# Prefetch and reordering across the Wo, gate/up and down phases: earlier weight and operand loads, early first down-operand splits, deferred H stores, split last-unit finish

A Trainium2 kernel in Tile, reviewed for correctness before it was run.

## The reference

~~~python
import numpy as np
import jax
import jax.numpy as jnp
def _softmax(x, axis=-1):
    return jax.nn.softmax(x, axis=axis)
def _gelu(x):
    return jax.nn.gelu(x, approximate=True)
def _silu(x):
    return jax.nn.silu(x)
def _sigmoid(x):
    return jax.nn.sigmoid(x)
def _layernorm(x, axis=-1, eps=1e-05):
    m = jnp.mean(x, axis=axis, keepdims=True)
    v = jnp.var(x, axis=axis, keepdims=True)
    return (x - m) / jnp.sqrt(v + eps)
def _scatter_add(tgt, idx, src, axis=0):
    return tgt.at[idx].add(src)
def _segment_sum(src, seg, n):
    return jax.ops.segment_sum(src, seg, n)
kernel_name = 'mk_seq_postln_d1_jaxref_r4_a90ee1'
def setup_inputs(seed: int=0):
    np.random.seed(seed)
    _w = jnp.asarray
    def _L0_attn_setup():
        import jax, jax.numpy as jnp
        import numpy as np
        B, S, DM = (2, 512, 512)
        H, KVH, HD = (16, 4, 128)
        REP = H // KVH
        ROPE_BASE = 10000.0
        EPS = 1e-06
        def _rope_tables(seq_len, dim):
            inv_freq = 1.0 / ROPE_BASE ** (jnp.arange(0, dim, 2, dtype=jnp.float32) / dim)
            t = jnp.arange(seq_len, dtype=jnp.float32)
            freqs = jnp.outer(t, inv_freq)
            emb = jnp.concatenate([freqs, freqs], -1)
            return (jnp.cos(emb), jnp.sin(emb))
        def _rotate_half(x):
            d = x.shape[-1] // 2
            return jnp.concatenate([-x[..., d:], x[..., :d]], axis=-1)
        key = jax.random.key(seed)
        k0, k1, k2, k3, k4 = jax.random.split(key, 5)
        w = lambda k, o, i: jax.random.normal(k, (o, i), jnp.float32) * (1.0 / np.sqrt(i))
        return {'x': jax.random.normal(k0, (B, S, DM), jnp.float32), 'Wq': w(k1, H * HD, DM), 'Wk': w(k2, KVH * HD, DM), 'Wv': w(k3, KVH * HD, DM), 'Wo': w(k4, DM, H * HD)}
    _L0_attn_in = _L0_attn_setup()
    def _L0_ffn_setup():
        import jax, jax.numpy as jnp
        import numpy as np
        HIDDEN = 512
        INTER = 2048
        SCALE = 64.0
        def fwht(x):
            orig_shape = x.shape
            n = orig_shape[-1]
            x = x.reshape(-1, n)
            h = 1
            while h < n:
                x = x.reshape(-1, n // (2 * h), 2, h)
                a, b = (x[:, :, 0, :], x[:, :, 1, :])
                x = jnp.stack([a + b, a - b], axis=2).reshape(-1, n)
                h *= 2
            return (x / jnp.sqrt(jnp.asarray(n, x.dtype))).reshape(orig_shape)
        key = jax.random.key(seed)
        ks = jax.random.split(key, 8)
        inp = jax.random.normal(ks[0], (4, 512, HIDDEN), dtype=jnp.float32)
        SU_ug = jnp.where(jax.random.bernoulli(ks[1], 0.5, (HIDDEN,)), 1.0, -1.0).astype(jnp.float32)
        SU_dp = jnp.where(jax.random.bernoulli(ks[2], 0.5, (INTER,)), 1.0, -1.0).astype(jnp.float32)
        Wscale_ug = jax.random.uniform(ks[3], (2 * INTER,), jnp.float32, 0.5, 1.5)
        Wscale_dp = jax.random.uniform(ks[4], (HIDDEN,), jnp.float32, 0.5, 1.5)
        W_up = jax.random.normal(ks[5], (INTER, HIDDEN), dtype=jnp.float32) * 0.02
        W_gate = jax.random.normal(ks[6], (INTER, HIDDEN), dtype=jnp.float32) * 0.02
        W_down = jax.random.normal(ks[7], (HIDDEN, INTER), dtype=jnp.float32) * 0.02
        return {'input': inp, 'SU_ug': SU_ug, 'SU_dp': SU_dp, 'Wscale_ug': Wscale_ug, 'Wscale_dp': Wscale_dp, 'W_up': W_up, 'W_gate': W_gate, 'W_down': W_down}
    _L0_ffn_in = _L0_ffn_setup()
    _d = {'L0_attn_x': _L0_attn_in['x'], 'L0_attn_Wq': _L0_attn_in['Wq'], 'L0_attn_Wk': _L0_attn_in['Wk'], 'L0_attn_Wv': _L0_attn_in['Wv'], 'L0_attn_Wo': _L0_attn_in['Wo'], 'L0_ffn_SU_ug': _L0_ffn_in['SU_ug'], 'L0_ffn_SU_dp': _L0_ffn_in['SU_dp'], 'L0_ffn_Wscale_ug': _L0_ffn_in['Wscale_ug'], 'L0_ffn_Wscale_dp': _L0_ffn_in['Wscale_dp'], 'L0_ffn_W_up': _L0_ffn_in['W_up'], 'L0_ffn_W_gate': _L0_ffn_in['W_gate'], 'L0_ffn_W_down': _L0_ffn_in['W_down']}
    _x0 = _d['L0_attn_x']
    _d['L0_attn_x'] = jax.random.normal(jax.random.fold_in(jax.random.key(seed), 1), (1, 4096, 512), dtype=_x0.dtype)
    del _x0
    return _d
def reference(L0_attn_x, L0_attn_Wq, L0_attn_Wk, L0_attn_Wv, L0_attn_Wo, L0_ffn_SU_ug, L0_ffn_SU_dp, L0_ffn_Wscale_ug, L0_ffn_Wscale_dp, L0_ffn_W_up, L0_ffn_W_gate, L0_ffn_W_down):
    def _L0_attn_ref(x, Wq, Wk, Wv, Wo):
        import jax, jax.numpy as jnp
        import numpy as np
        B, S, DM = (2, 512, 512)
        H, KVH, HD = (16, 4, 128)
        REP = H // KVH
        ROPE_BASE = 10000.0
        EPS = 1e-06
        def _rope_tables(seq_len, dim):
            inv_freq = 1.0 / ROPE_BASE ** (jnp.arange(0, dim, 2, dtype=jnp.float32) / dim)
            t = jnp.arange(seq_len, dtype=jnp.float32)
            freqs = jnp.outer(t, inv_freq)
            emb = jnp.concatenate([freqs, freqs], -1)
            return (jnp.cos(emb), jnp.sin(emb))
        def _rotate_half(x):
            d = x.shape[-1] // 2
            return jnp.concatenate([-x[..., d:], x[..., :d]], axis=-1)
        bsz, seq_len, _ = x.shape
        q = (x @ Wq.T).reshape(bsz, seq_len, H, HD).transpose(0, 2, 1, 3)
        k = (x @ Wk.T).reshape(bsz, seq_len, KVH, HD).transpose(0, 2, 1, 3)
        v = (x @ Wv.T).reshape(bsz, seq_len, KVH, HD).transpose(0, 2, 1, 3)
        cos, sin = _rope_tables(seq_len, HD)
        cos, sin = (cos[None, None], sin[None, None])
        q = q * cos + _rotate_half(q) * sin
        k = k * cos + _rotate_half(k) * sin
        k = jnp.repeat(k, REP, axis=1)
        v = jnp.repeat(v, REP, axis=1)
        qf = jax.nn.elu(q) + 1.0
        kf = jax.nn.elu(k) + 1.0
        qf_t = qf.transpose(2, 0, 1, 3)
        kf_t = kf.transpose(2, 0, 1, 3)
        v_t = v.transpose(2, 0, 1, 3)
        def step(carry, inp):
            state, z = carry
            q_s, k_s, v_s = inp
            state = state + k_s[..., :, None] * v_s[..., None, :]
            z = z + k_s
            num = jnp.einsum('bhe,bhed->bhd', q_s, state)
            den = jnp.einsum('bhe,bhe->bh', q_s, z)[..., None] + EPS
            return ((state, z), num / den)
        init = (jnp.zeros((bsz, H, HD, HD), x.dtype), jnp.zeros((bsz, H, HD), x.dtype))
        _, out = jax.lax.scan(step, init, (qf_t, kf_t, v_t))
        out = out.transpose(1, 0, 2, 3).reshape(bsz, seq_len, H * HD)
        return out @ Wo.T
    def _L0_ffn_ref(input, SU_ug, SU_dp, Wscale_ug, Wscale_dp, W_up, W_gate, W_down):
        import jax, jax.numpy as jnp
        import numpy as np
        HIDDEN = 512
        INTER = 2048
        SCALE = 64.0
        def fwht(x):
            orig_shape = x.shape
            n = orig_shape[-1]
            x = x.reshape(-1, n)
            h = 1
            while h < n:
                x = x.reshape(-1, n // (2 * h), 2, h)
                a, b = (x[:, :, 0, :], x[:, :, 1, :])
                x = jnp.stack([a + b, a - b], axis=2).reshape(-1, n)
                h *= 2
            return (x / jnp.sqrt(jnp.asarray(n, x.dtype))).reshape(orig_shape)
        n = SU_ug.shape[0]
        x = input.reshape(-1, n)
        x = fwht(x * SU_ug) / SCALE
        x_up = x @ W_up.T * (Wscale_ug[:INTER] * SCALE)
        x_gate = x @ W_gate.T * (Wscale_ug[INTER:] * SCALE)
        x = jax.nn.silu(x_gate) * x_up
        x = fwht(x * SU_dp) / SCALE
        x = x @ W_down.T * (Wscale_dp * SCALE)
        return x.reshape(input.shape)
    x = L0_attn_x
    x = _layernorm(x + _L0_attn_ref(x, L0_attn_Wq, L0_attn_Wk, L0_attn_Wv, L0_attn_Wo), axis=-1)
    x = _layernorm(x + _L0_ffn_ref(x, L0_ffn_SU_ug, L0_ffn_SU_dp, L0_ffn_Wscale_ug, L0_ffn_Wscale_dp, L0_ffn_W_up, L0_ffn_W_gate, L0_ffn_W_down), axis=-1)
    return x
_drawn_inputs = setup_inputs
def setup_inputs(seed=0):
    import zlib
    import numpy as np
    out = dict(_drawn_inputs(seed))
    spreads = {}
    factors = {}
    for name, (base, spread) in spreads.items():
        noise = np.random.default_rng([zlib.crc32(name.encode()), seed]).standard_normal(out[name].shape)
        drawn = base * np.exp(spread * noise) if base else spread * noise
        out[name] = jnp.asarray(drawn.astype(out[name].dtype))
    for name, factor in factors.items():
        out[name] = (out[name] * factor).astype(out[name].dtype)
    return out
~~~

## The kernel before

This version passed the check below.

Parts that the change does not touch are left out, as marked.

~~~python
from contextlib import ExitStack
import numpy as np
import concourse.bass as bass
import concourse.tile as tile
from concourse import mybir
from concourse._compat import with_exitstack
F32 = mybir.dt.float32
F32R = mybir.dt.float32r
I32 = mybir.dt.int32
AF = mybir.ActivationFunctionType
ALU = mybir.AluOpType
AX = mybir.AxisListType
PSUM = bass.MemoryType.PSUM
DRAM = bass.MemoryType.DRAM
NTOK, DM, NH, KVH, HD, INTER = 4096, 512, 16, 4, 128, 2048
TB = 256
NB = NTOK // TB
EPS_DEN = 1e-6
EPS_LN = 1e-5
QA = 5
SA = 1
TAIL = 4
LAG = 1
def rsqrt_small(nc, pool, v, tag):
    n = v.shape[1]
    y = pool.tile([128, n], F32, tag=tag + "y", name=tag + "y")
    a = pool.tile([128, n], F32, tag=tag + "a", name=tag + "a")
# ... lines 28 to 40 left out
):
    nc = tc.nc
    V, S, G, T = nc.vector, nc.scalar, nc.gpsimd, nc.tensor
# ... lines 44 to 51 left out
    cpool = ctx.enter_context(tc.tile_pool(name="cpool", bufs=1))
    wres = ctx.enter_context(tc.tile_pool(name="wres", bufs=28))
    praw = ctx.enter_context(tc.tile_pool(name="praw", bufs=3))
    pout = ctx.enter_context(tc.tile_pool(name="pout", bufs=3))
    dram = ctx.enter_context(tc.tile_pool(name="dram", bufs=1, space=DRAM))
    num_d = [dram.tile([128, KVH, 512], F32, name=f"num_d{t}") for t in range(32)]
    den_d = [dram.tile([KVH, 4, 2, 64], F32, name=f"den_d{t}") for t in range(32)]
    rec_d = [dram.tile([2048], F32, name=f"rec_d{t}") for t in range(32)]
    y_d = [dram.tile([128, DM], F32, name=f"y_d{t}") for t in range(32)]
    xs_d = [dram.tile([128, 2, 1024], F32, name=f"xs_d{b}") for b in range(NB)]
    yq_d = [[dram.tile([128, 2, 512], F32, name=f"yq_d{f}_{k}") for k in range(7)] for f in range(4)]
    was_d = [{k: dram.tile([128, 512], F32, name=f"was_d{p}{k}") for k in ("S1", "S2", "S3", "S4")} for p in range(8)]
    hop_d = [dram.tile([7, 2, 128, 8, 256], F32, name=f"hop_d{f}") for f in range(4)]
    wdop_d = [dram.tile([128, 8, 256], F32, name=f"wdop_d{k}") for k in range(7)]
    idt = cpool.tile([128, 128], F32, name="idt")
    rowm_s = cpool.tile([128, 1], F32, name="rowm_s")
    selr = cpool.tile([128, 4, 4], F32R, name="selr")
    sel32 = cpool.tile([128, 16], F32, name="sel32")
    def load_raw(src):
        raw = praw.tile([128, 512], F32, tag="raw", name="raw")
        dma(raw, src)
        return raw
    def hilo(hi, lo, src, eng=V):
        S.activation(hi, src, AF.Copy)
        eng.tensor_tensor(lo, src, hi.bitcast(F32), ALU.subtract)
    def load_w(src, pool=wres, eng=V, **kw):
        raw = load_raw(src)
        hi, lo = (pool.tile([128, 512], F32R, tag="w", name=n, **kw) for n in ("wh", "wl"))
        hilo(hi, lo, raw, eng)
        return hi, lo
    WO = []
# ... lines 83 to 87 left out
    def recip(b):
        dn = pout.tile([128, 2, 16], F32, tag="dn", name="dn", bufs=2)
# ... lines 90 to 95 left out
    def pre_rb(t, g, pin=False):
        rb = late["p"].tile([128, 512], F32, tag="rb", name="rb", bufs=5)
        dma(rb, rec_d[t][g * 512:(g + 1) * 512].partition_broadcast(128), pin)
        cur[t]["rb"].append(rb)
    def pre(t):
        if t in (12, 16):
            recip(NB - 2 + (t == 16))
        nt = late["p"].tile([128, 16, 128], F32, tag="nt", name="nt", bufs=2)
# ... lines 104 to 111 left out
        if t % 2 == 0:
            cur["yp"] = late["p"].tile([128, 2, DM], F32, tag="yp", name="yp", bufs=3)
        cur[t]["yp"] = cur["yp"]
        dma(cur["yp"][:, t % 2], x_n[t * 128:(t + 1) * 128])
    with ExitStack() as es:
        early = ExitStack()
        pe = early.enter_context(tc.tile_pool(name="ae", bufs=2, side="right"))
        p1 = es.enter_context(tc.tile_pool(name="a1", bufs=1))
        p2 = es.enter_context(tc.tile_pool(name="a2", bufs=2))
        p3 = es.enter_context(tc.tile_pool(name="a3", bufs=3))
        pmm = es.enter_context(tc.tile_pool(name="pmm", bufs=3, space=PSUM))
        psc = es.enter_context(tc.tile_pool(name="psc", bufs=1, space=PSUM))
        pnum = es.enter_context(tc.tile_pool(name="pnum", bufs=2, space=PSUM))
        pden = es.enter_context(tc.tile_pool(name="pden", bufs=1, space=PSUM))
        pst = es.enter_context(tc.tile_pool(name="pst", bufs=1, space=PSUM))
        ones4 = p1.tile([128, 4], F32, name="ones4")
        G.memset(ones4, 1.0)
        neg1 = p1.tile([128, 1], F32, name="neg1")
        G.memset(neg1, -1.0)
        W = {}
# ... lines 132 to 139 left out
        def load_x(n):
            b = n % NB
            hi = pe.tile([128, 4, 256], F32R, tag="xh", name="xh")
            lo = pe.tile([128, 4, 256], F32R, tag="xl", name="xl")
# ... lines 144 to 154 left out
            csb = pe.tile([128, 2, 256], F32, tag="csb", name="csb")
            dma(csb, cs[b])
            blk[n] = dict(xh=hi, xl=lo, csb=csb)
        def proj_v(n):
            s, b = divmod(n, NB)
            B = blk[n]
            ps = pmm.tile([128, 2, 256], F32, tag="mm", name="ps_v")
# ... lines 162 to 169 left out
            v32 = pe.tile([128, 2, 256], F32, tag="v32", name="v32")
            S.activation(v32, ps, AF.Copy)
            vhl = p1.tile([128, 2, 2, 256], F32R, tag="vhl", name="vhl")
# ... lines 173 to 175 left out
            vd = p2.tile([128, 2, 4, 256], F32R, tag="vd", name="vd")
# ... lines 177 to 180 left out
            vs = p1.tile([128, 2, 256], F32, tag="vs", name="vs")
# ... lines 182 to 188 left out
        def rope(ps, csb, f):
            cosb = csb[:, 0:1].to_broadcast([128, 2, 256])
            sinb = csb[:, 1:2].to_broadcast([128, 2, 256])
            sw = pe.tile([128, 2, 256], F32, tag="sw", name="sw", bufs=3)
# ... lines 193 to 197 left out
            x1 = pe.tile([128, 2, 256], F32, tag="x1", name="x1", bufs=3)
# ... lines 199 to 204 left out
        def proj(n, keys):
            B = blk[n]
            ps = pmm.tile([128, 2, 256], F32, tag="mm", name="ps_qk")
# ... lines 208 to 215 left out
        def proj_k(n):
            s, b = divmod(n, NB)
            B = blk[n]
            ps = proj(n, [("k", s, 0), ("k", s, 1)])
            kft = pe.tile([128, 2, 320], F32, tag="kft", name="kft")
# ... lines 221 to 225 left out
            khl = p2.tile([128, 2, 4, 2, 64], F32R, tag="khl", name="khl")
# ... lines 227 to 231 left out
            z = p2.tile([128, 2, 4], F32, tag="z", name="z")
            dz = p2.tile([128, 2, 4], F32, tag="dz", name="dz")
# ... lines 234 to 241 left out
        def nat_k(n):
            B = blk[n]
            kft = B["kft"]
            pt = pst.tile([128, 2, 2, 128], F32, tag="st", name="pt")
# ... lines 246 to 248 left out
            kfn = p1.tile([128, 2, 2, 128], F32, tag="kfn", name="kfn")
# ... lines 250 to 252 left out
        def state(n, g):
            s, b = divmod(n, NB)
            B = blk[n]
            ps = pst.tile([128, 4, 128], F32, tag="st", name="ps_s")
# ... lines 257 to 260 left out
            s32 = p3.tile([128, 4, 128], F32, tag="s32", name="s32")
# ... lines 262 to 270 left out
            sh = p3.tile([128, 4, 128], F32R, tag="sh", name="sh")
            sl = p3.tile([128, 4, 128], F32R, tag="sl", name="sl")
# ... lines 273 to 277 left out
        def proj_q(j):
            n, g, hp = j // 4, j // 2 % 2, j % 2
            s, b = divmod(n, NB)
            B = blk[n]
            ps = proj(n, [("q", s, g, 2 * hp), ("q", s, g, 2 * hp + 1)])
            f = yield from rope(ps, B["csb"], None)
            if hp == 0:
                B["q", g] = tuple(p3.tile([128, 4, 256], F32R, tag=t, name=t, bufs=4) for t in ("qh", "ql"))
# ... lines 286 to 289 left out
        def scores(j):
            n, g, p = slots[j]
            B = blk[n]
            qh, ql = B["q", g]
            pool, tag = (pmm, "mm") if j >= NQ - TAIL and j % 2 else (psc, "sc")
            ps = pool.tile([128, 2, 256], F32, tag=tag, name="ps_sc")
# ... lines 296 to 302 left out
            am = p2.tile([64, 512], F32, tag="am", name="am")
            A = p3.tile([128, 2, 256], F32R, tag="A", name="A", bufs=4)
# ... lines 305 to 315 left out
        def av(n, g, p):
            s, b = divmod(n, NB)
            B = blk[n]
            A = B.pop(("A", g, p))
# ... lines 320 to 322 left out
            if p == 0:
                B["den", g] = pden.tile([4, 256], F32, tag="den", name="ps_den")
            den = B["den", g]
            ps = pnum.tile([128, 2, 256], F32, tag="num", name="ps_num")
            for c2 in range(2):
                c = 2 * p + c2
                t = slice(64 * c, 64 * c + 64)
                ops = [(sh[:, c], qh[:, :, t]), (sh[:, c], ql[:, :, t]), (sl[:, c], qh[:, :, t]),
                       (B["vd"][:, 0, c, gs], A[:, c2]), (B["vd"][:, 1, c, gs], A[:, c2])]
                for i, (l, r) in enumerate(ops):
                    T.matmul(ps[:, c2], l, r, start=i == 0, stop=i == len(ops) - 1)
                T.matmul(den, selr[:, c], A[:, c2], start=c == 0, stop=c == 3)
            gg = 2 * s + g
            num = p3.tile([128, 4, 2, 64], F32, tag="num", name="num")
# ... lines 337 to 339 left out
            if p == 1:
                ds = pout.tile([4, 256], F32, tag="ds", name="ds", bufs=2)
                S.activation(ds, den, AF.Copy, bias=EPS_DEN)
                for j in range(2):
                    dma(den_d[2 * b + j][gg].rearrange("h c q -> c h q"),
                        ds[2 * j:2 * j + 2].rearrange("c (h q) -> c h q", h=4))
        def wcomb(p):
            r = {}
            for it in range(2):
                for kh in range(2):
                    x = wres.tile([128, 2, 2, 128], F32, tag="w", name="wq")
                    dma(x, wug[2 * p + it].rearrange("p (u k m) -> p u k m", u=2, k=4)[:, :, 2 * kh:2 * kh + 2])
                    r[it, kh] = x
            for key, o, a, b, op in (("S3", (0, 0), (0, 0), (1, 0), ALU.subtract), ("S1", (1, 0), (1, 0), (1, 1), ALU.add),
                                     ("S2", (1, 1), (0, 0), (1, 1), ALU.subtract), ("S4", (0, 1), (0, 1), (1, 1), ALU.add)):
                G.tensor_tensor(r[o], r[a], r[b], op)
                dma(was_d[p][key], r[o].rearrange("p u k m -> p (u k m)"))
        N = 2 * NB
        slots = [(n, g, p) for n in range(N) for g in range(2) for p in range(2)]
        NQ = len(slots)
# ... lines 360 to 363 left out
        dma(rowm_s, rowm)
        next(gx, None)
        for g in range(2):
            weights_k(0, g)
# ... lines 368 to 370 left out
        def go(gen):
            if gen is not None:
                next(gen, None)
        def run(gen):
            for _ in gen:
# ... lines 376 to 391 left out
        nsc = SA
        gk = gs1 = gv = None
        for i, (n, g, p) in enumerate(slots):
            nxt = n + 1 < N
# ... lines 396 to 407 left out
            if i == NQ - 3:
                early.close()
                late["s"] = ExitStack()
                late["p"] = late["s"].enter_context(tc.tile_pool(name="cl", bufs=2, side="right", reuse_waits="tile"))
# ... lines 412 to 415 left out
            if sl == (1, 0):
                go(gk)
            gq2 = proj_q(i + QA) if i + QA < NQ else None
            go(gq2)
            if sl == (0, 0):
                gk = proj_k(n + 1) if nxt else None
                go(gk)
                go(gs1)
                gs2 = state(n, 1)
                go(gs2)
            elif sl == (0, 1):
                gv = proj_v(n + 1) if nxt else None
                go(gv)
                go(gk)
                if n + 2 < N:
                    run(load_x(n + 2))
            elif sl == (1, 0):
                if nxt:
                    nat_k(n + 1)
            else:
                gs1 = state(n + 1, 0) if nxt else None
                go(gs1)
            go(gq)
            gsc = []
            while nsc < NQ and nsc <= i + SA + (i >= NQ - TAIL) + (i > NQ - TAIL):
                gsc.append(scores(nsc))
                go(gsc[-1])
                nsc += 1
            go(gq)
            if sl == (0, 0):
                go(gs2)
            elif sl == (0, 1):
                go(gv)
            elif sl == (1, 1):
                go(gs1)
            av(n, g, p)
# ... lines 452 to 455 left out
            gq = gq2
            if sl == (1, 0) and 18 <= n < 26:
                wcomb(n - 18)
            if sl == (1, 1):
                if NB + LAG <= n < N - 2 + LAG:
                    recip(n - NB - LAG)
                blk.pop(n - 1, None)
        pre(1)
    mid = ctx.enter_context(tc.tile_pool(name="mid", bufs=1, reuse_waits="tile"))
    sut = mid.tile([128, 4], F32, name="sut")
    wsc = mid.tile([128, 2, 16], F32, name="wsc")
    had32 = mid.tile([128, 128], F32, name="had32")
    hadr = mid.tile([128, 128], F32R, name="hadr")
    sudp = mid.tile([128, 16], F32, name="sudp")
    wsdp = mid.tile([128, DM], F32, name="wsdp")
    yop = ctx.enter_context(tc.tile_pool(name="yop", bufs=16, reuse_waits="tile"))
    def ytile(shape, dt, name):
        return yop.tile(list(shape), dt, tag="yo", name=name)
    def xtile(shape, dt, name):
        return mid.tile(list(shape), dt, tag="x4", name=name, bufs=2)
    def layer_norm(pool, xs, tag):
        n = len(xs)
        bs = pool.tile([128, n, 6], F32, tag="bs", name="bs")
        mv = pool.tile([128, n, 2], F32, tag="mv", name="mv")
        vv = pool.tile([128, n], F32, tag="vv", name="vv")
        nb = pool.tile([128, n], F32, tag="nb", name="nb")
        for j, x in enumerate(xs):
            V.bn_stats(bs[:, j], x)
            V.bn_aggr(mv[:, j], bs[:, j])
        V.tensor_scalar(vv, mv[:, :, 1], EPS_LN, None, ALU.add)
        rs = rsqrt_small(nc, pool, vv, tag)
        V.scalar_tensor_tensor(nb, mv[:, :, 0], -1.0, rs, ALU.mult, ALU.mult)
        for j, x in enumerate(xs):
            S.activation(x, x, AF.Identity, bias=nb[:, j:j + 1], scale=rs[:, j:j + 1])
    SEQ = ("a", "c", "a", "b", "a", "a", "b")
    WKEY = ("A11", "A12", "S2", "S1", "S3", "A22", "S4")
    YKEY = ("B11", "B21", "T2", "T1", "T3", "T4", "B22")
    def front(i, y2, spool, ptr, phd, alloc):
        f, c = divmod(i, 4)
        d = alloc[1]([128, 2, 4, 128], F32, "fd")
        for e in range(2):
# ... lines 497 to 499 left out
            for k in range(4):
                S.activation(ps[:, k], ps[:, k], AF.Copy, scale=sut[:, k:k + 1])
            hl = alloc[0]([128, 2, 4, 128], F32R, "fhl")
            hilo(hl[:, 0], hl[:, 1], ps)
            yield
            ps = phd([128, 4, 128], "ps_hd")
            T.matmul(ps, hadr, hl[:, 0], start=True, stop=False)
            T.matmul(ps, hadr, hl[:, 1], start=False, stop=True)
            pa = ps.rearrange("p (a b) m -> p a b m", b=2)
            odd = spool.tile([128, 2, 128], F32, tag="odd", name="odd", bufs=1)
            S.activation(odd, pa[:, :, 1], AF.Copy)
            da = d[:, e].rearrange("p (a b) m -> p a b m", b=2)
            V.tensor_tensor(da[:, :, 0], pa[:, :, 0], odd, ALU.add)
            V.tensor_tensor(da[:, :, 1], pa[:, :, 0], odd, ALU.subtract)
            yield
        q = alloc[0]([128, 2, 2, 2, 128], F32, "fq")
        G.tensor_tensor(q[:, 0], d[:, :, 0:2], d[:, :, 2:4], ALU.add)
        G.tensor_tensor(q[:, 1], d[:, :, 0:2], d[:, :, 2:4], ALU.subtract)
        def put(key, x):
            dma(yq_d[f][YKEY.index(key)][:, :, c * 128:(c + 1) * 128], x)
        yield
        put("B11", q[:, 0, 0])
        put("B21", q[:, 1, 0])
        put("B22", q[:, 1, 1])
        put("T3", d[:, 1, 2:4])
        yield
        tt = alloc[1]([128, 3, 2, 128], F32, "ft")
        G.tensor_tensor(tt[:, 0], q[:, 0, 1], q[:, 0, 0], ALU.subtract)
        G.tensor_tensor(tt[:, 1], tt[:, 0], q[:, 1, 1], ALU.subtract)
        G.tensor_tensor(tt[:, 2], tt[:, 1], q[:, 1, 0], ALU.add)
        yield
        put("T1", tt[:, 0])
        put("T2", tt[:, 1])
        put("T4", tt[:, 2])
    def yload(f, s):
        raw = (xtile if f else ytile)([128, 2, 512], F32, "yraw")
        dma(raw, yq_d[f][s])
        return raw
    def ysplit(s, raw):
        hi, lo = (ytile([128, 2, 512], F32R, n) for n in ("yoh", "yol"))
        if YKEY[s] == "T3":
            S.activation(hi, raw, AF.Copy, scale=-2.0)
            V.scalar_tensor_tensor(lo, raw, -2.0, hi.bitcast(F32), ALU.mult, ALU.subtract)
        else:
            hilo(hi, lo, raw)
        return hi, lo
    def step(g, n=1):
        for _ in range(n):
            if g is not None:
                next(g, None)
    YOPS = {}
    RAW, AOP = {}, {}
    def aload(n, s, x):
        p, key = n % 8, WKEY[s]
        if key[0] == "A":
            it, kh = 2 * p + (key[1] == "2"), key[2] == "2"
            dma(x, wug[it].rearrange("p (u k m) -> p u k m", u=2, k=4)[:, :, 2 * kh:2 * kh + 2])
        else:
            dma(x, was_d[p][key].rearrange("p (u k m) -> p u k m", u=2, k=2))
        RAW[n, s] = x
    def asplit(n, s):
        hi, lo = (wres.tile([128, 2, 2, 128], F32R, tag="w", name=x) for x in ("woh", "wol"))
        hilo(hi, lo, RAW.pop((n, s)))
        AOP[n, s] = (hi, lo)
    with ExitStack() as es:
        p2 = es.enter_context(tc.tile_pool(name="c2", bufs=2, reuse_waits="tile"))
        pwo = es.enter_context(tc.tile_pool(name="pwo", bufs=3, space=PSUM, reuse_waits="tile"))
        pfd = es.enter_context(tc.tile_pool(name="pfd", bufs=1, space=PSUM, reuse_waits="tile"))
        pon = es.enter_context(tc.tile_pool(name="pon", bufs=2, space=PSUM, reuse_waits="tile"))
        def norm_o(t, g):
            c = cur[t]
            rb = c["rb"][g].rearrange("p (h n) -> p h n", h=4)
            if g % 2 == 0:
                o32 = pon.tile([128, 4, 128], F32, tag="on", name="ps_on")
                V.tensor_tensor(o32, c["nt"][:, 4 * g:4 * g + 4], rb, ALU.mult)
            else:
                o32 = p2.tile([128, 4, 128], F32, tag="o32", name="o32")
                G.tensor_tensor(o32, c["nt"][:, 4 * g:4 * g + 4], rb, ALU.mult)
            hi, lo = (p2.tile([128, 4, 128], F32R, tag="o", name=n, bufs=8) for n in ("oh", "ol"))
            hilo(hi, lo, o32)
            c[g] = (hi, lo)
        load_wo(NH)
        for h in (NH - 2, NH - 1):
            w = xtile([128, 2, 512], F32R, "wx")
            hilo(w[:, 0], w[:, 1], load_raw(wo[h]))
            WO.append((w[:, 0], w[:, 1]))
        for g in range(KVH):
            norm_o(0, g)
        dma(sut, su_ug)
        dma(wsc, ws_ug)
        V.tensor_scalar(wsc, wsc, float(1.0 / np.sqrt(np.float32(DM))), None, ALU.mult)
        dma(had32, had)
        V.tensor_copy(hadr, had32)
        dma(sudp, su_dp)
        V.tensor_tensor(wsc[:, 0], wsc[:, 0], sudp, ALU.mult)
        dma(wsdp, ws_dp.partition_broadcast(128))
        V.tensor_scalar(wsdp, wsdp, float(1.0 / np.sqrt(np.float32(INTER))), None, ALU.mult)
        def prep_down(qq):
            res = []
            for q in (qq, qq + 4):
                hl = []
                for j in range(2):
                    raw = praw.tile([128, 8, 64], F32, tag="raw", name="draw")
                    dma(raw, wd[q][:, 8 * j:8 * j + 8])
                    x = ytile([128, 2, 8, 64], F32R, "dhl")
                    hilo(x[:, 0], x[:, 1], raw)
                    hl.append(x)
                    yield
                a = ytile([128, 16, 64], F32, "dba")
                for j in range(2):
                    ps = pfd.tile([128, 8, 64], F32, tag="fd", name="ps_fd")
                    T.matmul(ps, hadr, hl[j][:, 0], start=True, stop=False)
                    T.matmul(ps, hadr, hl[j][:, 1], start=False, stop=True)
                    V.tensor_tensor(a[:, 8 * j:8 * j + 8], ps,
                                    wsdp[:, None, q * 64:(q + 1) * 64].to_broadcast([128, 8, 64]), ALU.mult)
                    yield
                for stp in range(4):
                    w = 1 << stp
                    b = ytile([128, 16, 64], F32, "dbb")
                    aa = a.rearrange("p (n r w) d -> p n r w d", r=2, w=w)
                    bb = b.rearrange("p (n r w) d -> p n r w d", r=2, w=w)
                    for r, op in ((0, ALU.add), (1, ALU.subtract)):
                        G.tensor_tensor(bb[:, :, r], aa[:, :, 0], aa[:, :, 1], op)
                    a = b
                    yield
                res.append(a)
            b11, b21 = (res[0].rearrange("p (i r) d -> p i r d", r=2)[:, :, r] for r in range(2))
            b12, b22 = (res[1].rearrange("p (i r) d -> p i r d", r=2)[:, :, r] for r in range(2))
            tt = [ytile([128, 2, 8, 64], F32, "dt") for _ in range(2)]
            B = {"B11": b11, "B21": b21, "B22": b22, "T3": tt[0][:, 0], "T1": tt[0][:, 1],
                 "T2": tt[1][:, 0], "T4": tt[1][:, 1]}
            fn = {"T3": (b22, b12, ALU.subtract), "T1": (b12, b11, ALU.subtract),
                  "T2": (B["T1"], b22, ALU.subtract), "T4": (B["T2"], b21, ALU.add)}
            for key in ("B11", "B21", "B22", "T3", "T1", "T2", "T4"):
                if key in fn:
                    G.tensor_tensor(B[key], *fn[key])
                dma(wdop_d[YKEY.index(key)][:, :, qq * 64:(qq + 1) * 64], B[key])
                if key in fn:
                    yield
        def prep_all():
            for qq in range(4):
                yield from prep_down(qq)
        def wo_front(i, y2):
            yield from front(i, y2, p2, lambda s, n: pfd.tile(s, F32, tag="tr", name=n),
                             lambda s, n: pfd.tile(s, F32, tag="hd", name=n), (ytile, ytile))
        gd = prep_all()
        fr = []
        raws = []
        for t in range(32):
            if t + 2 < 32:
                pre(t + 2)
            ps = pwo.tile([128, DM], F32, tag="wo", name="ps_wo")
            i = 0
# ... lines 653 to 668 left out
            y = yp[:, t % 2]
            V.tensor_tensor(y, ps, y, ALU.add)
            cur.pop(t)
            if t % 2:
                layer_norm(p2, [yp[:, 0], yp[:, 1]], "r1")
                ylast = yp
                if t < 24:
                    fr.append(wo_front(t // 2, [yp[:, 0], yp[:, 1]]))
            if t % 2 == 0 and t or t == 31:
                for j in range(2):
                    dma(y_d[t - t % 2 - 2 * (t < 31) + j], ylast[:, j])
            if t >= 1:
                step(gd, 4)
            for x in list(fr):
                step(x, 3)
            fr = fr[-3:]
            if 24 <= t < 31:
                YOPS[t - 24] = ysplit(t - 24, yload(0, t - 24))
            if t >= 29 and t < 31:
                x = late["p"].tile([128, 16, 128], F32, tag="nt", name="araw0", bufs=2)
                x = x.rearrange("p (s u k) m -> p s u k m", s=4, u=2)
                for s in range(4 * (t - 29), min(7, 4 * (t - 29) + 4)):
                    aload(0, s, x[:, s % 4])
        late["s"].close()
    pgu = ctx.enter_context(tc.tile_pool(name="pgu", bufs=2, space=PSUM, reuse_waits="tile"))
    rp = ctx.enter_context(tc.tile_pool(name="rp", bufs=10, reuse_waits="tile"))
    BW = [None] * 7
    HR, HOP, YN, bank = {}, {}, {}, {}
    units = [(f, jp) for f in range(4) for jp in range(2)]
    def h_load(n, s):
        f, jp = units[n]
        HR[n, s] = []
        for qd in range(4):
            raw = rp.tile([128, 2, 256], F32, tag="ar", name="hraw")
            dma(raw, hop_d[f][s, jp, :, 2 * qd:2 * qd + 2])
            HR[n, s].append(raw)
    def load_b(s):
        RAW["b", s] = []
        for j in range(4):
            x = rp.tile([128, 2, 256], F32, tag="ar", name="braw")
            dma(x, wdop_d[s][:, 2 * j:2 * j + 2])
            RAW["b", s].append(x)
    def split_b(s):
        raw = RAW.pop(("b", s))
        ops = [[], []]
        for j in range(2):
            hl = [wres.tile([128, 2, 256], F32R, tag="w", name=x) for x in ("wdh", "wdl")]
            hilo(*hl, raw[j])
            for l in range(2):
                ops[l] += [hl[l][:, 0], hl[l][:, 1]]
        hl = [ytile([128, 4, 256], F32R, x) for x in ("wdzh", "wdzl")]
        for j in range(2):
            hilo(hl[0][:, 2 * j:2 * j + 2], hl[1][:, 2 * j:2 * j + 2], raw[2 + j], G if j else V)
        for l in range(2):
            ops[l] += [hl[l][:, r] for r in range(4)]
        BW[s] = ops
    with ExitStack() as es:
        pa = es.enter_context(tc.tile_pool(name="g1", bufs=1, reuse_waits="tile"))
        def utile(name):
            return pa.tile([128, 512], F32, tag="u", name=name, bufs=16)
        def araw(name):
            return rp.tile([128, 2, 2, 128], F32, tag="ar", name=name)
        def ff_front(i):
            y2 = []
            for e in range(2):
                y = utile("y_nat")
                dma(y, y_d[2 * i + e])
                y2.append(y)
            yield
            yield from front(i, y2, pa, lambda s, n: pgu.tile(s, F32, tag="a", name=n, bufs=4),
                             lambda s, n: pgu.tile(s, F32, tag="a", name=n, bufs=4), (ytile, xtile))
        for s in range(7):
            aload(1, s, araw("A"))
        NS = 32
        yraw, late_puts = [], []
        fr = None
        for n in range(NS):
            f, p = divmod(n, 8)
            bank, sv, c = {}, {}, {}
            def emit(u, q, x):
                if u == 1:
                    S.activation(x, x, AF.Silu)
                    c["g", q] = x
                else:
                    G.tensor_tensor(x, x, c.pop(("g", q)), ALU.mult)
                    c["h", q] = x
            if n in (1, 2, 4, 5):
                step(fr, 9)
                fr = ff_front(12 + (1, 2, 4, 5).index(n))
            new = {}
            for s, tag in enumerate(SEQ):
                first = SEQ.index(tag) == s
                wh, wl = AOP.pop((n, s))
                yh, yl = YOPS[s]
                for u in (1, 0):
                    if first:
                        bank[tag, u] = pgu.tile([128, 512], F32, tag=tag, name="ps_" + tag, bufs=4 if tag == "a" else 2)
                    ps = bank[tag, u]
                    i = 0
                    for k in range(2):
                        for w, y in ((wh, yh), (wh, yl), (wl, yh)):
                            T.matmul(ps, w[:, u, k], y[:, k], start=first and i == 0, stop=i == 5,
                                     skip_group_check=not first)
                            i += 1
                    it = 2 * p + (s >= 4 and s < 6)
                    sc = wsc[:, u, it:it + 1]
                    if s in (0, 2, 4):
                        x = pa.tile([128, 512], F32, tag="sv", name="sv", bufs=6)
                        S.activation(x, ps, AF.Copy, scale=sc)
                        sv[s, u] = x
                    if s in (1, 4, 6):
                        src, k, q = {1: (ps, 0, 0), 4: (bank.get(("b", u)), 4, 3), 6: (ps, 2, 1)}[s]
                        x = utile("cc")
                        V.scalar_tensor_tensor(x, src, sc, sv[k, u], ALU.mult, ALU.add)
                        emit(u, q, x)
                    if s == 5:
                        if u == 1:
                            x = utile("sg")
                            S.activation(x, ps, AF.Silu, scale=sc)
                            c["g", 2] = x
                        else:
                            x = c.pop(("g", 2))
                            V.scalar_tensor_tensor(x, ps, sc, x, ALU.mult, ALU.mult)
                            c["h", 2] = x
                if n and s in (1, 2, 3):
                    for _ in range(3):
                        if late_puts:
                            late_puts.pop(0)()
                if n + 1 < NS:
                    asplit(n + 1, s)
                if n + 2 < NS:
                    aload(n + 2, s, araw("A"))
                if p == 7:
                    if f < 3:
                        new[s] = ysplit(s, yraw[s])
                        if s < 5:
                            yraw.append(yload(f + 1, s + 2))
                    else:
                        if s == 0:
                            load_b(0)
                            load_b(1)
                        if s in (1, 3, 5):
                            split_b(s // 2)
                        if s == 1:
                            load_b(2)
                        if s == 5:
                            h_load(0, 0)
                step(fr)
            if p == 6 and f < 3:
                yraw = [yload(f + 1, 0), yload(f + 1, 1)]
            YOPS.update(new)
            H = {"A11": c["h", 0], "A12": c["h", 2], "A21": c["h", 1], "A22": c["h", 3]}
            def put(key, f=f, p=p, H=H):
                dma(hop_d[f][WKEY.index(key)].rearrange("j p i t -> p j i t")[:, :, p],
                    H[key].rearrange("p (j t) -> p j t", j=2))
            late_puts = [lambda k=k, put=put: put(k) for k in ("A11", "A12", "A22", "S1", "S3", "S2", "S4")]
            for key, x0, x1, op in (("S1", "A21", "A22", ALU.add), ("S3", "A11", "A21", ALU.subtract),
                                    ("S2", "S3", "A22", ALU.subtract), ("S4", "A12", "S2", ALU.add)):
                H[key] = utile("h" + key)
                G.tensor_tensor(H[key], H[x0], H[x1], op)
        for put in late_puts:
            put()
    with ExitStack() as es:
        pd = es.enter_context(tc.tile_pool(name="d1", bufs=2, reuse_waits="tile"))
        order = [(n, s) for n in range(len(units)) for s in range(7)]
        for n in range(1, len(units)):
            order.remove((n, 0))
            order.insert(order.index((n - 1, 5)), (n, 0))
        def y_load(n):
            f, jp = units[n]
            YN[n] = []
            for half in range(2):
                y = (pd.tile([128, 2, 512], F32, tag="yn", name="yres") if half else
                     xtile([128, 2, 512], F32, "yres"))
                for j in range(2):
                    dma(y[:, j], y_d[8 * f + 2 * (2 * jp + j) + half])
                YN[n].append(y)
        def h_split(n, s):
            HOP[n, s] = []
            for qd, raw in enumerate(HR.pop((n, s))):
                hi, lo = (pd.tile([128, 2, 256], F32R, tag="ad", name=x, bufs=19) for x in ("hah", "hal"))
                hilo(hi, lo, raw, G if qd == 1 or (qd == 3 and s % 2) else V)
                HOP[n, s].append((hi, lo))
        def finish(n, half):
            f, jp = units[n]
            y = YN[n][half]
            layer_norm(pd, [y[:, 0], y[:, 1]], "r2")
            for j in range(2):
                t = 8 * f + 2 * (2 * jp + j) + half
                dma(out[t * 128:(t + 1) * 128], y[:, j])
        h_split(*order[0])
        h_load(*order[1])
        load_b(3)
        y_load(0)
        for idx, (n, s) in enumerate(order):
            if idx + 1 < len(order):
                h_split(*order[idx + 1])
            if n == 0 and s + 3 < 7:
                split_b(s + 3)
            if idx + 2 < len(order):
                h_load(*order[idx + 2])
            if n == 0 and s + 4 < 7:
                load_b(s + 4)
            if s == 3 and n + 1 < len(units):
                y_load(n + 1)
            tag = SEQ[s]
            first = SEQ.index(tag) == s
            if first:
                bank[n, tag] = pgu.tile([128, 2, 256], F32, tag=tag, name="ps_d" + tag, bufs=4 if tag == "a" else 2)
            ps = bank[n, tag]
            ops = HOP.pop((n, s))
            i = 0
            for ip in range(8):
                qd, r = divmod(ip, 2)
                for j in range(2):
                    js = slice(j * 128, (j + 1) * 128)
                    for al, bl in ((0, 0), (0, 1), (1, 0)):
                        T.matmul(ps[:, j], ops[qd][al][:, r, js], BW[s][bl][ip], start=first and i == 0, stop=i >= 45,
                                 skip_group_check=True)
                        i += 1
            y0, y1 = YN[n]
            lo, hi = slice(0, 256), slice(256, 512)
            def acc(y, cols, src):
                V.tensor_tensor(y[:, :, cols], src, y[:, :, cols], ALU.add)
            if s in (0, 1):
                acc(y0, lo, ps)
            elif s == 2:
                acc(y0, hi, ps)
            elif s == 4:
                acc(y1, hi, ps)
                acc(y1, hi, bank[n, "b"])
            elif s == 5:
                acc(y1, lo, ps)
                finish(n, 1)
            elif s == 6:
                acc(y0, hi, ps)
                finish(n, 0)
def _layout(inp):
# ... lines 907 to 921 left out
    arr["wug"] = c(np.stack([tk(inp["L0_ffn_W_up"], 16), tk(inp["L0_ffn_W_gate"], 16)], axis=2)).reshape(16, 128, 1024)
    arr["wd"] = c(np.asarray(inp["L0_ffn_W_down"]).reshape(8, 64, 16, 128).transpose(0, 3, 2, 1))
    inv = f(1.0) / np.power(f(10000.0), np.arange(0, HD, 2, dtype=f) / f(HD))
    fr = np.outer(np.arange(NTOK, dtype=f), inv.astype(f)).astype(f)
# ... lines 926 to 933 left out
    arr["sel"] = c(np.tile(np.eye(4, dtype=f).reshape(1, 16), (128, 1)))
# ... lines 935 to 938 left out
_ORDER = ["x_t", "x_n", "wq", "wk", "wv", "wo", "su_ug", "su_dp", "ws_ug", "ws_dp", "wug", "wd",
          "cs", "ident", "had", "sel", "rowm"]
def kernel(**inputs):
# ... lines 942 to 946 left out
    for name in _ORDER:
        a = np.ascontiguousarray(lay[name])
        arrays[f"in_{name}_dram"] = a
        args.append(nc.dram_tensor(f"in_{name}_dram", a.shape, mybir.dt.from_np(a.dtype), kind="ExternalInput").ap())
    args.append(nc.dram_tensor("out_0_dram", (NTOK, DM), F32, kind="ExternalOutput").ap())
    with tile.TileContext(nc, schedule_with_timeline_sim=True) as tc:
        kernel_body(tc, *args)
    r = _run(nc, [arrays], core_ids=[0])
    return r.results[0]["out_0_dram"].reshape(1, NTOK, DM)
~~~

## The change

The change takes DMA latency off the critical path at the phase boundaries. Raw W_down tiles are loaded two ahead of `prep_down`, and the first Y operands one step ahead of `ysplit`. The first two H operands and the first W_down operands are loaded and split while the last gate/up trips still run, and the last H stores move into the down phase. The matmuls of the very last step run one output row tile after the other, so the first row tile's layer norm overlaps the second row tile's matmuls.

~~~diff
--- before.py
+++ after.py
@@ -593,15 +593,23 @@
         dma(sudp, su_dp)
         V.tensor_tensor(wsc[:, 0], wsc[:, 0], sudp, ALU.mult)
         dma(wsdp, ws_dp.partition_broadcast(128))
         V.tensor_scalar(wsdp, wsdp, float(1.0 / np.sqrt(np.float32(INTER))), None, ALU.mult)
+        dq = [(q, j) for qq in range(4) for q in (qq, qq + 4) for j in range(2)]
+        draws = []
+        def draw_next():
+            if dq:
+                q, j = dq.pop(0)
+                raw = praw.tile([128, 8, 64], F32, tag="raw", name="draw")
+                dma(raw, wd[q][:, 8 * j:8 * j + 8])
+                draws.append(raw)
         def prep_down(qq):
             res = []
             for q in (qq, qq + 4):
                 hl = []
                 for j in range(2):
-                    raw = praw.tile([128, 8, 64], F32, tag="raw", name="draw")
-                    dma(raw, wd[q][:, 8 * j:8 * j + 8])
+                    raw = draws.pop(0)
+                    draw_next()
                     x = ytile([128, 2, 8, 64], F32R, "dhl")
                     hilo(x[:, 0], x[:, 1], raw)
                     hl.append(x)
                     yield
@@ -642,8 +650,9 @@
         def wo_front(i, y2):
             yield from front(i, y2, p2, lambda s, n: pfd.tile(s, F32, tag="tr", name=n),
                              lambda s, n: pfd.tile(s, F32, tag="hd", name=n), (ytile, ytile))
         gd = prep_all()
+        yraws = []
         fr = []
         raws = []
         for t in range(32):
             if t + 2 < 32:
@@ -677,14 +686,20 @@
             if t % 2 == 0 and t or t == 31:
                 for j in range(2):
                     dma(y_d[t - t % 2 - 2 * (t < 31) + j], ylast[:, j])
             if t >= 1:
-                step(gd, 4)
+                if not draws:
+                    draw_next()
+                    draw_next()
+                else:
+                    step(gd, 4)
             for x in list(fr):
                 step(x, 3)
             fr = fr[-3:]
             if 24 <= t < 31:
-                YOPS[t - 24] = ysplit(t - 24, yload(0, t - 24))
+                YOPS[t - 24] = ysplit(t - 24, yraws.pop(0))
+            if 23 <= t < 30:
+                yraws.append(yload(0, t - 23))
             if t >= 29 and t < 31:
                 x = late["p"].tile([128, 16, 128], F32, tag="nt", name="araw0", bufs=2)
                 x = x.rearrange("p (s u k) m -> p s u k m", s=4, u=2)
                 for s in range(4 * (t - 29), min(7, 4 * (t - 29) + 4)):
@@ -721,8 +736,14 @@
             hilo(hl[0][:, 2 * j:2 * j + 2], hl[1][:, 2 * j:2 * j + 2], raw[2 + j], G if j else V)
         for l in range(2):
             ops[l] += [hl[l][:, r] for r in range(4)]
         BW[s] = ops
+    def h_split_x(s, his, los):
+        HOP[0, s] = []
+        for qd, raw in enumerate(HR.pop((0, s))):
+            hi, lo = (x[qd // 2][:, 2 * (qd % 2):2 * (qd % 2) + 2] for x in (his, los))
+            hilo(hi, lo, raw, G if qd == 3 else V)
+            HOP[0, s].append((hi, lo))
     with ExitStack() as es:
         pa = es.enter_context(tc.tile_pool(name="g1", bufs=1, reuse_waits="tile"))
         def utile(name):
             return pa.tile([128, 512], F32, tag="u", name=name, bufs=16)
@@ -802,18 +823,30 @@
                     if f < 3:
                         new[s] = ysplit(s, yraw[s])
                         if s < 5:
                             yraw.append(yload(f + 1, s + 2))
-                    else:
-                        if s == 0:
-                            load_b(0)
-                            load_b(1)
-                        if s in (1, 3, 5):
-                            split_b(s // 2)
-                        if s == 1:
-                            load_b(2)
-                        if s == 5:
-                            h_load(0, 0)
+                    elif s == 0:
+                        hx = [xtile([128, 4, 256], F32R, "hxh") for _ in range(2)]
+                        hx += [ytile([128, 4, 256], F32R, x) for x in ("hxl", "hxl", "hxh", "hxh", "hxl", "hxl")]
+                        h_split_x(0, hx[0:2], hx[2:4])
+                        h_load(0, 1)
+                    elif s == 2:
+                        split_b(0)
+                        load_b(1)
+                    elif s == 3:
+                        h_split_x(1, hx[4:6], hx[6:8])
+                        load_b(2)
+                    elif s == 4:
+                        split_b(1)
+                        h_load(0, 2)
+                    elif s == 6:
+                        split_b(2)
+                        load_b(3)
+                elif n == NS - 2:
+                    if s == 4:
+                        h_load(0, 0)
+                    elif s == 6:
+                        load_b(0)
                 step(fr)
             if p == 6 and f < 3:
                 yraw = [yload(f + 1, 0), yload(f + 1, 1)]
             YOPS.update(new)
@@ -825,10 +858,8 @@
             for key, x0, x1, op in (("S1", "A21", "A22", ALU.add), ("S3", "A11", "A21", ALU.subtract),
                                     ("S2", "S3", "A22", ALU.subtract), ("S4", "A12", "S2", ALU.add)):
                 H[key] = utile("h" + key)
                 G.tensor_tensor(H[key], H[x0], H[x1], op)
-        for put in late_puts:
-            put()
     with ExitStack() as es:
         pd = es.enter_context(tc.tile_pool(name="d1", bufs=2, reuse_waits="tile"))
         order = [(n, s) for n in range(len(units)) for s in range(7)]
         for n in range(1, len(units)):
@@ -855,39 +886,64 @@
             layer_norm(pd, [y[:, 0], y[:, 1]], "r2")
             for j in range(2):
                 t = 8 * f + 2 * (2 * jp + j) + half
                 dma(out[t * 128:(t + 1) * 128], y[:, j])
-        h_split(*order[0])
-        h_load(*order[1])
-        load_b(3)
+        def finish_last(n, j, y, ps, bs):
+            f, jp = units[n]
+            t = 8 * f + 2 * (2 * jp + j)
+            V.tensor_tensor(y[:, 256:512], ps, y[:, 256:512], ALU.add)
+            V.bn_stats(bs[:, 1], y[:, 256:512])
+            mv = pd.tile([128, 2], F32, tag="mv2", name="mv2")
+            vv = pd.tile([128, 1], F32, tag="vv2", name="vv2")
+            nb = pd.tile([128, 1], F32, tag="nb2", name="nb2")
+            V.bn_aggr(mv, bs)
+            V.tensor_scalar(vv, mv[:, 1:2], EPS_LN, None, ALU.add)
+            rs = rsqrt_small(nc, pd, vv, "r3")
+            V.scalar_tensor_tensor(nb, mv[:, 0:1], -1.0, rs, ALU.mult, ALU.mult)
+            S.activation(y[:, 0:256], y[:, 0:256], AF.Identity, bias=nb, scale=rs)
+            V.tensor_scalar(y[:, 256:512], y[:, 256:512], rs, nb, ALU.mult, ALU.add)
+            dma(out[t * 128:(t + 1) * 128], y)
         y_load(0)
         for idx, (n, s) in enumerate(order):
-            if idx + 1 < len(order):
+            if 0 < idx and idx + 1 < len(order):
                 h_split(*order[idx + 1])
             if n == 0 and s + 3 < 7:
                 split_b(s + 3)
-            if idx + 2 < len(order):
+            if 0 < idx and idx + 2 < len(order):
                 h_load(*order[idx + 2])
             if n == 0 and s + 4 < 7:
                 load_b(s + 4)
+            if idx > 0:
+                for put in late_puts[:3]:
+                    put()
+                late_puts = late_puts[3:]
             if s == 3 and n + 1 < len(units):
                 y_load(n + 1)
             tag = SEQ[s]
             first = SEQ.index(tag) == s
             if first:
                 bank[n, tag] = pgu.tile([128, 2, 256], F32, tag=tag, name="ps_d" + tag, bufs=4 if tag == "a" else 2)
             ps = bank[n, tag]
             ops = HOP.pop((n, s))
+            last = idx == len(order) - 1
+            y0, y1 = YN[n]
+            if last:
+                bs = pd.tile([128, 2, 2, 6], F32, tag="bs2", name="bs2", bufs=1)
+                for j in range(2):
+                    V.bn_stats(bs[:, j, 0], y0[:, j, 0:256])
             i = 0
-            for ip in range(8):
+            for ip, j in ([(ip, j) for j in range(2) for ip in range(8)] if last else
+                          [(ip, j) for ip in range(8) for j in range(2)]):
                 qd, r = divmod(ip, 2)
-                for j in range(2):
-                    js = slice(j * 128, (j + 1) * 128)
-                    for al, bl in ((0, 0), (0, 1), (1, 0)):
-                        T.matmul(ps[:, j], ops[qd][al][:, r, js], BW[s][bl][ip], start=first and i == 0, stop=i >= 45,
-                                 skip_group_check=True)
-                        i += 1
-            y0, y1 = YN[n]
+                js = slice(j * 128, (j + 1) * 128)
+                for al, bl in ((0, 0), (0, 1), (1, 0)):
+                    T.matmul(ps[:, j], ops[qd][al][:, r, js], BW[s][bl][ip], start=first and i == 0,
+                             stop=i >= 45 or last and i == 23, skip_group_check=True)
+                    i += 1
+                if last and ip == 7:
+                    finish_last(n, j, y0[:, j], ps[:, j], bs[:, j])
+            if last:
+                continue
             lo, hi = slice(0, 256), slice(256, 512)
             def acc(y, cols, src):
                 V.tensor_tensor(y[:, :, cols], src, y[:, :, cols], ALU.add)
             if s in (0, 1):
~~~

## The check

The check is the build for the chip, then a run in the instruction-level simulator with its race detector on. The run must end, and the outputs must be finite and agree with the reference within bounds. The ways it can end:

A. it passes
B. a data race: two accesses to the same memory (SBUF, PSUM or DRAM) that nothing orders, a PSUM bank conflict among them
C. a semaphore race: a wait that different increments can meet, or an increment or clear that is not ordered with a wait and can change what the wait sees
D. deadlock or hang: instructions wait on each other for ever, whether the build finds the cycle, the simulator stops, or the run times out
E. NaN or inf turns up in an output or on the way
F. wrong values: finite, but they differ from the reference by more than the check allows
G. a read of memory that was never written or still holds another tile's data, or an access out of bounds
H. the build refuses the kernel: no space, an operand or instruction that the hardware rules do not allow, or a check of the builder such as low-precision accumulation
I. the chip stops the program with an error

## The review, before the run

**W_down preparation in the Wo loop (least trusted).** `dq` holds 16 loads. At t=1 `draws` is empty, so two loads are issued. From t=2 on, `step(gd, 4)` runs as long as `draws` is non-empty.

Each `prep_down` makes 20 yields: per q there are two for the splits, two for the matmuls and four for the butterflies, then four for the Strassen combinations. The pops fall on calls 1, 2, 9 and 10 of each 20. For `prep_down(3)` these are calls 61, 62, 69 and 70.

`draw_next` keeps two tiles queued until pop 14. Pop 16, on call 70, leaves `draws == []` with `dq` empty. Calls 69 to 72 are made at t = 2 + 17 = 19.

From t=20 to t=31 the test `if not draws:` is therefore always true. Both `draw_next()` calls do nothing, and `step(gd, 4)` is never reached again. Calls 73 to 81 are lost. They hold the butterflies for q=7 and every `dma(wdop_d[YKEY.index(key)][:, :, qq * 64:(qq + 1) * 64], B[key])` for qq=3.

The old loop made 31 × 4 = 124 calls and finished at t=21. No visible line drains `gd` after the loop. A hidden `step(gd)` before t=2 would pop an empty list. Only an unseen later step could save this.

The consequence is that columns 192:256 of all seven `wdop_d` tiles are never written. `load_b` reads `wdop_d[s][:, 2 * j:2 * j + 2]`, all 256 columns. The first such read is now `load_b(0)` at n=30, s=6. Those bytes are NaN fill, and they go into `hilo` and then every down matmul.

**H stores after their pool closes (second).** `late_puts` now runs inside the `d1` block, reading `utile` tiles of `g1`. If releases depend on every accessor, `d1` tiles simply wait for these DMAs, which need only finished H data. A builder that forbids use after close would refuse it, and one that fixes releases at close would leave a race.

**`ar` slots (10).** At n=30, s=4, two A tiles remain and H(0,0) adds four. At n=31 the count stays at eight: b0 with h1, then b1 with h1, b1 with b2, b2 with h2, and h2 with b3. Safe.

**`yo` slots (16).** At n=31 the live count after each allocation is at most 14. In the down phase it peaks at 16, at `split_b(4)`. `split_b(5)` then reuses the hx tiles that trips 0 and 1 have freed. Safe.

**`x4` slots (2).** `hx[0:2]` holds both until the first down matmuls, and `y_load(0)` waits for them. Those matmuls do not need y. No cycle.

**`w` slots (28).** 14 AOP tiles plus 12 BW tiles, then 28 BW tiles. Safe.

**Split and load order.** `HOP[0,0]` and `HOP[0,1]` come from `h_split_x`. At idx 1 `h_split` takes (0,2), loaded at n=31, s=4. The slices `2 * (qd % 2):2 * (qd % 2) + 2` match the [128,2,256] raws.

**Y prefetch.** There are seven `yload` calls at t=23..29 and seven pops at t=24..30. Safe.

**Last unit.** Both halves of `ps` share one PSUM bank, and `finish_last` reads `ps[:, 0]` before the j=1 matmuls are issued. The PSUM page of the Trainium skill says engines colliding in a bank and quadrant raise an error, but Tile orders same-bank accesses within a tensor. `y0` low columns are final after s=1, so the early `bn_stats` is valid. `start` stays false for s=6.

**SBUF.** The visible pools in the down phase come to about 211.5 kB of roughly 213 kB. The new small tags add about 0.4 kB. Tight, but it probably fits.

**Numerics.** The two-chunk `bn_aggr` has equal counts, and precision elsewhere is unchanged.

Chances: A 5%, B 4%, C 1%, D 4%, E 24%, F 4%, G 48%, H 9%, I 1%.

Forecast: G.

## The result

The version produced NaN or inf.

~~~text
NonfiniteError: wdop_d0_277 has 16384 nan elements, 25%
~~~

## The repair

A later version passed the same check. Against the failing version:

~~~diff
--- before.py
+++ after.py
@@ -645,18 +645,20 @@
                 if key in fn:
                     yield
         def prep_all():
             for qq in range(4):
                 yield from prep_down(qq)
         def wo_front(i, y2):
             yield from front(i, y2, p2, lambda s, n: pfd.tile(s, F32, tag="tr", name=n),
                              lambda s, n: pfd.tile(s, F32, tag="hd", name=n), (ytile, ytile))
         gd = prep_all()
+        draw_next()
+        draw_next()
         yraws = []
         fr = []
         raws = []
         for t in range(32):
             if t + 2 < 32:
                 pre(t + 2)
             ps = pwo.tile([128, DM], F32, tag="wo", name="ps_wo")
             i = 0
             for g in range(KVH):
@@ -681,23 +683,19 @@
             if t % 2:
                 layer_norm(p2, [yp[:, 0], yp[:, 1]], "r1")
                 ylast = yp
                 if t < 24:
                     fr.append(wo_front(t // 2, [yp[:, 0], yp[:, 1]]))
             if t % 2 == 0 and t or t == 31:
                 for j in range(2):
                     dma(y_d[t - t % 2 - 2 * (t < 31) + j], ylast[:, j])
             if t >= 1:
-                if not draws:
-                    draw_next()
-                    draw_next()
-                else:
-                    step(gd, 4)
+                step(gd, 4)
             for x in list(fr):
                 step(x, 3)
             fr = fr[-3:]
             if 24 <= t < 31:
                 YOPS[t - 24] = ysplit(t - 24, yraws.pop(0))
             if 23 <= t < 30:
                 yraws.append(yload(0, t - 23))
             if t >= 29 and t < 31:
                 x = late["p"].tile([128, 16, 128], F32, tag="nt", name="araw0", bufs=2)
~~~

## Which parts matter

Each of these was run through the same check:

- only the part of the repair at lines 654 to 654 (from `yraws = []`) of the failing version: produced NaN or inf, as before
- only the part of the repair at lines 690 to 694 (from `if not draws:`) of the failing version: was refused by the build ("IndexError: pop from empty list /   line 690, in kernel_body: step(gd, 4) /   line 549, in step: next(g, None)")

## Why

The fault is the guard in the Wo loop: `if not draws:` issues two `draw_next()` calls, and only its `else` branch reaches `step(gd, 4)`. The test is meant to fill the queue once, at the start. The queue is empty a second time at the end, while `prep_down` still has work to do that needs no more raw tiles.

**The count.** `dq` holds 16 loads. At t=1 `draws` is empty, so two loads are issued and the generator does not move. From t=2 each trip makes four calls.

One `prep_down` takes 20 calls. It pops on calls 1, 2, 9 and 10 of each 20. The last four calls are the ones that write `wdop_d`.

Each pop is followed by `draw_next()`, so two tiles stay queued until `dq` runs out, after pop 14. Pops 15 and 16 then empty the queue. Pop 16 is call 70, and calls 69 to 72 are made at t=19.

From t=20 to t=31 `not draws` is true, `draw_next()` does nothing because `dq` is empty, and `step(gd, 4)` is never reached. Calls 73 to 80 never happen. They are the four butterflies for q=7 and all seven `dma(wdop_d[YKEY.index(key)][:, :, qq * 64:(qq + 1) * 64], B[key])` with qq=3. Columns 192 to 255 of every `wdop_d` tile are never written.

**The message.** Columns 192 to 255 are 64 of 256, which is the 25%. The 16384 elements at 25% make 65536 in all, which is 128 × 2 × 256. That is the size of one read `wdop_d[s][:, 2 * j:2 * j + 2]` in `load_b`. The name `wdop_d0` fits `load_b(0)`, which this version emits at n = NS - 2, s = 6. The simulator fills unwritten memory with NaN, and the DRAM tile shows it.

**The repair.** Two changes are needed together. Removing the branch makes `step(gd, 4)` unconditional, so 31 trips give 124 calls and call 80 falls at t=20. The two `draw_next()` calls before the loop fill the queue for the first pop.

The part runs confirm both:
- The prefill alone still gave NaN. The guard then stalls one trip earlier, after t=18.
- The unconditional step alone failed the build with `IndexError: pop from empty list`, because t=1 popped from an empty `draws`.

This is a cure and not a silencing. All seven writes for qq=3 are now issued, and nothing about the check changes.

The early H splits, the deferred `late_puts`, the Y prefetch and `finish_last` have nothing to do with the failure. The repair leaves them as they are and that version passed.

The evidence does not settle which of the four reads in `load_b(0)` tripped first. The other six `wdop_d` tiles were not reported; by the code they have the same gap.

## On a chip

Yes, it would do harm: a chip would load whatever bytes lie in columns 192 to 255 of each `wdop_d` tile, use them as down-projection weights, and then spread the damage over whole output rows through the final layer norm. This rests on the code; what those DRAM bytes would hold on a chip is not shown.

## The review in hindsight

The review found the cause and placed it first. The deciding step was counting yields per `prep_down` against pops: "Pop 16, on call 70, leaves `draws == []` with `dq` empty", and from that the stall from t=20 and the missing columns 192:256. The tool's 25% confirms it.

It named the cause but chose G, with E at 24%. Its own sentence pointed to E: "Those bytes are NaN fill, and they go into `hilo`". The simulator fills never-written memory with NaN. `wdop_d` is a DRAM tile with its own name, in a pool with `bufs=1`, and it had simply not been fully written. So the first symptom was to be a nonfinite value at the read.

The range "Calls 73 to 81 are lost" holds: the lost work is in calls 73 to 80, and call 81 would only have ended the generator.

The doubt over `late_puts` running after the `g1` pool closes is answered by the repaired version, which keeps that code and passed.

## What to carry to other kernels

When a prefetch queue is added to a generator that is stepped from a loop, do not let "queue empty" decide whether the generator advances: empty means both "not started" and "all inputs taken". Count the calls after the last pop and check that they are still made, especially those that write the result. Fill the queue once before the loop and step without a condition; here either half of that alone failed. A NaN share such as 25% can equal the share of one missing slice in the tile it names, so compare it with the slices that the loop writes.
